# LoRA kernel: the adapter A table split before its transposes, its copies shared between ScalarE and VectorE, and a reshaped prologue, id reads and tail

A Trainium2 kernel in raw Bass, reviewed for correctness before it was run.

## The reference

~~~python
import numpy as np
import jax
import jax.numpy as jnp
def _softmax(x, axis=-1):
    return jax.nn.softmax(x, axis=axis)
def _gelu(x):
    return jax.nn.gelu(x, approximate=True)
def _silu(x):
    return jax.nn.silu(x)
def _sigmoid(x):
    return jax.nn.sigmoid(x)
def _layernorm(x, axis=-1, eps=1e-05):
    m = jnp.mean(x, axis=axis, keepdims=True)
    v = jnp.var(x, axis=axis, keepdims=True)
    return (x - m) / jnp.sqrt(v + eps)
def _scatter_add(tgt, idx, src, axis=0):
    return tgt.at[idx].add(src)
def _segment_sum(src, seg, n):
    return jax.ops.segment_sum(src, seg, n)
kernel_name = 'mk_cond_resid_d1_seqx_r4_3d6235'
def setup_inputs(seed: int=0):
    np.random.seed(seed)
    _w = jnp.asarray
    def _rec_inputs():
        import jax
        import jax.numpy as jnp
        _rk = jax.random.key(seed)
        x = -0.000125 + 0.9999 * jax.random.normal(jax.random.fold_in(_rk, 1), (64, 64, 1024), jnp.float32)
        _lenS = 64 - jax.random.randint(jax.random.fold_in(_rk, 7), (64,), 0, max(1, 64 // 4) + 1, jnp.int32)
        _lenS2 = 64 - jax.random.randint(jax.random.fold_in(_rk, 8), (64,), 0, max(1, 64 // 4) + 1, jnp.int32)
        itok_B_3_7 = jax.random.randint(jax.random.fold_in(_rk, 11), (64,), 3, 8, jnp.int32)
        return (x, itok_B_3_7)
    x, itok_B_3_7 = _rec_inputs()
    def _L0_cond_setup():
        import jax, jax.numpy as jnp
        import numpy as np
        RANK = 16
        ALPHA = 16.0
        SCALING = ALPHA / RANK
        N_ADAPTERS = 8
        IN_F = 1024
        OUT_F = 1024
        BATCH = 4
        SEQ = 512
        key = jax.random.key(seed)
        kx, ka, kb, ki = jax.random.split(key, 4)
        x = jax.random.normal(kx, (BATCH, SEQ, IN_F), dtype=jnp.float32)
        A = jax.random.normal(ka, (N_ADAPTERS, OUT_F, RANK), dtype=jnp.float32) * 0.02
        B = jax.random.normal(kb, (N_ADAPTERS, RANK, IN_F), dtype=jnp.float32) * 0.02
        adapter_ids = jax.random.randint(ki, (BATCH,), 0, N_ADAPTERS, dtype=jnp.int32)
        return {'x': x, 'A': A, 'B': B, 'adapter_ids': adapter_ids}
    _L0_cond_all = _L0_cond_setup()
    _L0_cond_in = {k: v for k, v in _L0_cond_all.items() if k in ('A', 'B')}
    del _L0_cond_all
    return {'x': x, 'itok_B_3_7': itok_B_3_7, 'L0_cond_A': _L0_cond_in['A'], 'L0_cond_B': _L0_cond_in['B']}
def reference(x, itok_B_3_7, L0_cond_A, L0_cond_B):
    import jax
    import jax.numpy as jnp
    def _L0_cond_ref(x, A, B, adapter_ids):
        import jax, jax.numpy as jnp
        import numpy as np
        RANK = 16
        ALPHA = 16.0
        SCALING = ALPHA / RANK
        N_ADAPTERS = 8
        IN_F = 1024
        OUT_F = 1024
        BATCH = 4
        SEQ = 512
        B_sel = B[adapter_ids]
        A_sel = A[adapter_ids]
        Bx = jnp.einsum('bni,bri->bnr', x, B_sel)
        out = jnp.einsum('bnr,bor->bno', Bx, A_sel)
        return out * SCALING
    x = x + _L0_cond_ref(x, L0_cond_A, L0_cond_B, itok_B_3_7)
    return x
_drawn_inputs = setup_inputs
def setup_inputs(seed=0):
    import zlib
    import numpy as np
    out = dict(_drawn_inputs(seed))
    spreads = {}
    factors = {}
    for name, (base, spread) in spreads.items():
        noise = np.random.default_rng([zlib.crc32(name.encode()), seed]).standard_normal(out[name].shape)
        drawn = base * np.exp(spread * noise) if base else spread * noise
        out[name] = jnp.asarray(drawn.astype(out[name].dtype))
    for name, factor in factors.items():
        out[name] = (out[name] * factor).astype(out[name].dtype)
    return out
~~~

## The kernel before

This version passed the check below.

~~~python
from contextlib import ExitStack
import numpy as np
import concourse.bass as bass
from concourse import mybir
def lora_kernel(nc: bass.Bass, x: bass.AP, ids: bass.AP, a_in: bass.AP, b_in: bass.AP, out: bass.AP):
    F32, F32R, I32 = mybir.dt.float32, mybir.dt.float32r, mybir.dt.int32
    ALU = mybir.AluOpType
    SEQS, SEQ, D = x.shape
    ADAPTERS, RANK, _ = b_in.shape
    P = 128
    CHUNKS = D // P
    PER_TILE = P // SEQ
    DUOS = SEQS // (2 * PER_TILE)
    DUO_SEQS = 2 * PER_TILE
    GROUP = 8
    GROUPS = DUOS // GROUP
    BANK = 512
    HALF = CHUNKS // 2
    Q = D // P
    QUAD = 2 * RANK
    K_UP = 4 * RANK
    A_PIECE = 2
    B_UNITS = 2
    A_UNITS = ADAPTERS
    UP_SHARE = (0, 2, 3, 3)
    rows = x.rearrange("s t d -> (s t) d")
    out_rows = out.rearrange("s t d -> (s t) d")
    ctx = ExitStack()
    with ctx:
        def sb(name, shape, dt=F32):
            return ctx.enter_context(nc.sbuf_tensor(name, shape, dt))
        def pb(name, shape):
            return ctx.enter_context(nc.psum_tensor(name, shape, F32))
        def sem(name):
            return ctx.enter_context(nc.semaphore(name))
        x_ring = sb("x_ring", [P, GROUP * 2 * D])
        a_nat = sb("a_nat", [P, ADAPTERS, Q, RANK])
        a_rep = sb("a_rep", [P, ADAPTERS, Q, K_UP])
        b_nat = sb("b_nat", [ADAPTERS * RANK, D])
        id_row = sb("id_row", [1, SEQS + 2 * DUO_SEQS], I32)
        b_table = sb("b_table", [P, ADAPTERS * CHUNKS * RANK])
        a_high = [sb(f"a_high{i}", [K_UP, D], F32R) for i in range(2)]
        a_table = sb("a_table", [K_UP, ADAPTERS * D], F32R)
        rest_rows = sb("rest_rows", [K_UP, 1])
        ident = sb("ident", [P, P])
        x_t = [sb(f"x_t{i}", [P, CHUNKS, 2, P]) for i in range(2)]
        b_duo = [sb(f"b_duo{i}", [P, CHUNKS, 2, PER_TILE * QUAD]) for i in range(2)]
        bx_parts = [sb(f"bx_parts{i}", [K_UP, 2, PER_TILE, P], F32R) for i in range(2)]
        t_bank = [pb(f"t_bank{i}", [P, BANK]) for i in range(2)]
        bx_bank = [pb(f"bx_bank{i}", [P, BANK]) for i in range(2)]
        y_banks = [pb(f"y_banks{i}", [P, D]) for i in range(2)]
        ids_loaded = sem("ids_loaded")
        ids_padded = sem("ids_padded")
        a_loaded = sem("a_loaded")
        b_loaded = sem("b_loaded")
        a_repeated = sem("a_repeated")
        x_loaded = [sem(f"x_loaded{i}") for i in range(GROUP)]
        stored = [sem(f"stored{i}") for i in range(GROUP)]
        ident_steps = sem("ident_steps")
        rest_steps = sem("rest_steps")
        parts_zeroed = sem("parts_zeroed")
        t_filled = sem("t_filled")
        t_copied = sem("t_copied")
        b_gathered = sem("b_gathered")
        bx_done = sem("bx_done")
        high_done = sem("high_done")
        parts_done = sem("parts_done")
        a_high_done = sem("a_high_done")
        y_filled = sem("y_filled")
        y_drained = sem("y_drained")
        block = ctx.enter_context(nc.Block())
        def x_slot(slot):
            return x_ring[:, slot * 2 * D:(slot + 1) * 2 * D].rearrange("p (t d) -> p t d", t=2)
        def duo_rows(dram, duo):
            return dram[duo * 2 * P:(duo + 1) * 2 * P, :].rearrange("(t p) d -> p t d", p=P)
        def read_ids(engine, duo, duos):
            return nc.values_load_multi_w_load_instructions(
                id_row[0:1, bass.ds((duo + 1) * DUO_SEQS, duos * DUO_SEQS)], engines=[engine.engine],
                min_val=0, max_val=ADAPTERS - 1)[1]
        @block.sync
        def _(sp):
            sp.dma_start(id_row[:, DUO_SEQS:DUO_SEQS + SEQS], ids.rearrange("(o s) -> o s", o=1)).then_inc(ids_loaded, 16)
            sp.dma_start(b_nat[:, :], b_in.rearrange("a r i -> (a r) i")).then_inc(b_loaded, 16)
            sp.dma_start(x_slot(0), duo_rows(rows, 0)).then_inc(x_loaded[0], 16)
            sp.dma_start(a_nat[:, :, :, :].rearrange("p a q r -> p a (q r)"),
                         a_in.rearrange("a (p q) r -> p a (q r)", q=Q)).then_inc(a_loaded, 16)
            for duo in range(1, GROUP):
                sp.dma_start(x_slot(duo), duo_rows(rows, duo)).then_inc(x_loaded[duo], 16)
            for duo in range(DUOS):
                slot = duo % GROUP
                sp.wait_ge(y_drained, A_UNITS + 2 * (duo + 1))
                sp.dma_start(duo_rows(out_rows, duo), x_slot(slot)).then_inc(stored[slot], 16)
                nxt = duo - 1 + GROUP
                if duo >= 1 and nxt < DUOS:
                    sp.wait_ge(stored[nxt % GROUP], 16 * (nxt // GROUP))
                    sp.dma_start(x_slot(nxt % GROUP), duo_rows(rows, nxt)).then_inc(x_loaded[nxt % GROUP], 16)
            for slot in range(GROUP):
                sp.wait_ge(stored[slot], 16 * GROUPS)
        @block.gpsimd
        def _(pool):
            nc.gpsimd.memset(id_row[:, 0:DUO_SEQS], 0).then_inc(ids_padded, 1)
            nc.gpsimd.memset(id_row[:, DUO_SEQS + SEQS:], 0).then_inc(ids_padded, 1)
            nc.gpsimd.memset(ident[:, :], 0.0).then_inc(ident_steps, 1)
            nc.gpsimd.memset(rest_rows[:, :], -1.0).then_inc(rest_steps, 1)
            pool.wait_ge(ident_steps, 1)
            nc.gpsimd.affine_select(out=ident[:, :], in_=ident[:, :], compare_op=ALU.not_equal, fill=1.0,
                                    base=0, pattern=[[-1, P]], channel_multiplier=1).then_inc(ident_steps, 1)
            for step, (first, fill) in enumerate([(3 * RANK, 0.0), (2 * RANK, -1.0), (RANK, 0.0)]):
                pool.wait_ge(rest_steps, step + 1)
                nc.gpsimd.affine_select(out=rest_rows[:, :], in_=rest_rows[:, :], compare_op=ALU.is_ge, fill=fill,
                                        base=-first, pattern=[[0, 1]], channel_multiplier=1).then_inc(rest_steps, 1)
            for i in range(2):
                nc.gpsimd.memset(bx_parts[i][:, :, :, :].bitcast(F32), 0.0).then_inc(parts_zeroed, 1)
        @block.tensor
        def _(pe):
            pe.wait_ge(ident_steps, 2)
            pe.wait_ge(b_loaded, 16)
            for unit in range(B_UNITS):
                for c in range(HALF):
                    last = nc.tensor.transpose(t_bank[unit][:, c * P:(c + 1) * P],
                                               b_nat[:, (unit * HALF + c) * P:(unit * HALF + c + 1) * P], ident[:, :])
                last.then_inc(t_filled, 1)
            for a in range(A_UNITS):
                pe.wait_ge(a_repeated, a // A_PIECE + 1)
                if a >= 2:
                    pe.wait_ge(y_drained, a - 1)
                for q in range(Q):
                    last = nc.tensor.transpose(y_banks[a % 2][0:K_UP, q * P:(q + 1) * P], a_rep[:, a, q, :], ident[:, :])
                last.then_inc(y_filled, 1)
            def transpose_unit(g, u, v):
                half, tile = v // 2, v % 2
                n = B_UNITS + 4 * (GROUP * g + u) + v
                if v == 0:
                    pe.wait_ge(x_loaded[u], 16 * (g + 1))
                pe.wait_ge(t_copied, n - 1)
                for c in range(HALF):
                    at = (u * 2 + tile) * D + (half * HALF + c) * P
                    last = nc.tensor.transpose(t_bank[v % 2][:, c * P:(c + 1) * P], x_ring[:, at:at + P], ident[:, :])
                last.then_inc(t_filled, 1)
            def down(g, u, chunks):
                duo = GROUP * g + u
                for c in chunks:
                    if c == 0:
                        pe.wait_ge(b_gathered, duo + 1)
                    if c % HALF == 0:
                        pe.wait_ge(t_copied, B_UNITS + 4 * duo + 2 * (c // HALF + 1))
                    for tile in range(2):
                        last = nc.tensor.matmul(bx_bank[u % 2][64 * tile:64 * tile + PER_TILE * QUAD, 0:P],
                                                b_duo[u % 2][:, c, tile, :], x_t[u % 2][:, c, tile, :],
                                                start=(c == 0), stop=(c == CHUNKS - 1))
                if chunks[-1] == CHUNKS - 1:
                    last.then_inc(bx_done, 1)
            def up_steps(duo, parity, adapters):
                pe.wait_ge(parts_done, duo + 1)
                for tile in range(2):
                    pe.wait_ge(y_drained, A_UNITS + 2 * duo + tile - 1)
                    for s in range(PER_TILE):
                        for h in range(D // BANK):
                            last = nc.tensor.matmul(
                                y_banks[tile][:, h * BANK:(h + 1) * BANK], bx_parts[parity][:, tile, s, :],
                                a_table[:, bass.ds(adapters[tile * PER_TILE + s] * D + h * BANK, BANK)],
                                start=(s == 0), stop=(s == PER_TILE - 1))
                            if s == PER_TILE - 1 and h == D // BANK - 1:
                                last.then_inc(y_filled, 1)
                            yield
            def step(g, u, adapters, ahead=True, behind=True):
                up = up_steps(GROUP * g + u - 1, (u - 1) % 2, adapters) if behind else iter(())
                for v in range(4):
                    if ahead:
                        transpose_unit(g + (u + 1) // GROUP, (u + 1) % GROUP, v)
                    for _ in range(UP_SHARE[v]):
                        next(up, None)
                    down(g, u, [2 * v, 2 * v + 1])
                for _ in up:
                    pass
            for v in range(4):
                transpose_unit(0, 0, v)
            pe.wait_ge(ids_loaded, 16)
            pe.wait_ge(ids_padded, 2)
            with pe.Fori(0, GROUPS) as g:
                adapters = read_ids(pe, GROUP * g - 1, GROUP)
                for u in range(GROUP):
                    own = adapters[u * DUO_SEQS:(u + 1) * DUO_SEQS]
                    if u == 0:
                        with pe.If(g):
                            step(g, u, own)
                        with pe.Else():
                            step(g, u, own, behind=False)
                    elif u == GROUP - 1:
                        with pe.If(GROUPS - 1 - g):
                            step(g, u, own)
                        with pe.Else():
                            step(g, u, own, ahead=False)
                    else:
                        step(g, u, own)
            for _ in up_steps(DUOS - 1, (DUOS - 1) % 2, read_ids(pe, DUOS - 1, 1)):
                pass
        @block.scalar
        def _(act):
            for unit in range(B_UNITS):
                act.wait_ge(t_filled, unit + 1)
                nc.scalar.copy(
                    b_table[:, :].rearrange("p (a c r) -> p c a r", a=ADAPTERS, c=CHUNKS)
                    [:, unit * HALF:(unit + 1) * HALF],
                    t_bank[unit][:, :].rearrange("p (c a r) -> p c a r", c=HALF, a=ADAPTERS)).then_inc(t_copied, 1)
            for a in range(A_UNITS):
                act.wait_ge(y_filled, a + 1)
                if a >= 2:
                    act.wait_ge(y_drained, a - 1)
                nc.scalar.copy(a_high[a % 2][:, :], y_banks[a % 2][0:K_UP, :]).then_inc(a_high_done, 1)
            act.wait_ge(ids_loaded, 16)
            act.wait_ge(ids_padded, 2)
            act.wait_ge(t_copied, B_UNITS)
            act.wait_ge(parts_zeroed, 2)
            def prepare(g, u, adapters):
                for k in range(DUO_SEQS):
                    tile, s = k // PER_TILE, k % PER_TILE
                    source = b_table[:, bass.ds(adapters[k] * (CHUNKS * RANK), CHUNKS * RANK)]
                    last = nc.scalar.copy(
                        b_duo[u % 2][:, :, tile, s * QUAD:(s + 1) * QUAD].rearrange("p c (e r) -> p c e r", e=2),
                        source.rearrange("p (c r) -> p c r", c=CHUNKS).unsqueeze(2)
                        .to_broadcast([P, CHUNKS, 2, RANK]))
                    if k == DUO_SEQS - 1:
                        last.then_inc(b_gathered, 1)
                    half, tile = k // 2, k % 2
                    act.wait_ge(t_filled, B_UNITS + 4 * (GROUP * g + u) + k + 1)
                    nc.scalar.copy(x_t[u % 2][:, half * HALF:(half + 1) * HALF, tile, :],
                                   t_bank[k % 2][:, :].rearrange("p (c n) -> p c n", c=HALF)).then_inc(t_copied, 1)
            def split_high(g, u):
                duo = GROUP * g + u
                act.wait_ge(bx_done, duo + 1)
                act.wait_ge(y_filled, A_UNITS + 2 * duo - 2)
                for k in range(DUO_SEQS):
                    tile, s = k // PER_TILE, k % PER_TILE
                    last = nc.scalar.copy(bx_parts[u % 2][0:QUAD, tile, s, s * SEQ:(s + 1) * SEQ],
                                          bx_bank[u % 2][64 * tile + QUAD * s:64 * tile + QUAD * (s + 1),
                                                         s * SEQ:(s + 1) * SEQ])
                last.then_inc(high_done, 1)
            prepare(0, 0, read_ids(act, 0, 1))
            with act.Fori(0, GROUPS) as g:
                adapters = read_ids(act, GROUP * g + 1, GROUP)
                for u in range(GROUP):
                    own = adapters[u * DUO_SEQS:(u + 1) * DUO_SEQS]
                    if u < GROUP - 1:
                        prepare(g, u + 1, own)
                    else:
                        with act.If(GROUPS - 1 - g):
                            prepare(g + 1, 0, own)
                    split_high(g, u)
        @block.vector
        def _(dve):
            dve.wait_ge(a_loaded, 16)
            for a in range(0, ADAPTERS, A_PIECE):
                nc.vector.tensor_copy(
                    a_rep[:, a:a + A_PIECE, :, :].rearrange("p a q (e r) -> p (a q) e r", r=RANK),
                    a_nat[:, a:a + A_PIECE, :, :].rearrange("p a q r -> p (a q) r").unsqueeze(2)
                    .to_broadcast([P, A_PIECE * Q, K_UP // RANK, RANK])).then_inc(a_repeated, 1)
            dve.wait_ge(rest_steps, 4)
            for a in range(A_UNITS):
                dve.wait_ge(a_high_done, a + 1)
                nc.vector.scalar_tensor_tensor(
                    a_table[:, a * D:(a + 1) * D].rearrange("k (p q) -> k q p", q=Q),
                    a_high[a % 2][:, :].rearrange("k (q p) -> k q p", q=Q), rest_rows[:, 0:1],
                    y_banks[a % 2][0:K_UP, :].rearrange("k (q p) -> k q p", q=Q),
                    op0=ALU.mult, op1=ALU.add).then_inc(y_drained, 1)
            def split_rest(duo, parity):
                dve.wait_ge(high_done, duo + 1)
                for k in range(DUO_SEQS):
                    tile, s = k // PER_TILE, k % PER_TILE
                    cols = slice(s * SEQ, (s + 1) * SEQ)
                    last = nc.vector.tensor_tensor(
                        bx_parts[parity][QUAD:2 * QUAD, tile, s, cols],
                        bx_bank[parity][64 * tile + QUAD * s:64 * tile + QUAD * (s + 1), cols],
                        bx_parts[parity][0:QUAD, tile, s, cols], ALU.subtract)
                last.then_inc(parts_done, 1)
            def add_x(duo, slot):
                for tile in range(2):
                    dve.wait_ge(y_filled, A_UNITS + 2 * duo + tile + 1)
                    here = x_ring[:, bass.ds(slot * (2 * D) + tile * D, D)]
                    nc.vector.tensor_tensor(here, y_banks[tile][:, :], here, ALU.add).then_inc(y_drained, 1)
            with dve.Fori(0, GROUPS) as g:
                with dve.Fori(0, GROUP // 2) as two:
                    for parity in range(2):
                        slot = two * 2 + parity
                        split_rest(g * GROUP + slot, parity)
                        add_x(g * GROUP + slot, slot)
def kernel(x, itok_B_3_7, L0_cond_A, L0_cond_B):
    import concourse.bacc as bacc
    from concourse.bass_utils import run_bass_kernel_spmd
    nc = bacc.Bacc("TRN2", target_bir_lowering=False, num_devices=1)
    arrays, args = {}, []
    for name, a in (("x", x), ("ids", itok_B_3_7), ("A", L0_cond_A), ("B", L0_cond_B)):
        a = np.ascontiguousarray(a)
        arrays[f"in_{name}"] = a
        args.append(nc.dram_tensor(f"in_{name}", a.shape, mybir.dt.from_np(a.dtype), kind="ExternalInput").ap())
    out = nc.dram_tensor("out_y", x.shape, mybir.dt.float32, kind="ExternalOutput").ap()
    lora_kernel(nc, *args, out)
    return run_bass_kernel_spmd(nc, [arrays], core_ids=[0]).results[0]["out_y"]
~~~

## The change

The change shortens the start and the end of the kernel. A is split once into rounded high and rest parts in its natural layout, so each transposed adapter only needs a copy into `a_table`. VectorE copies the even adapters and ScalarE the odd ones, while TensorE interleaves those units with the first x transposes. Adapter ids are read one duo at a time, all up-projection matmuls move to the later half of a step, and the last duo is stored as two half transfers.

~~~diff
--- before.py
+++ after.py
@@ -18,12 +18,12 @@
     HALF = CHUNKS // 2
     Q = D // P
     QUAD = 2 * RANK
     K_UP = 4 * RANK
-    A_PIECE = 2
     B_UNITS = 2
     A_UNITS = ADAPTERS
-    UP_SHARE = (0, 2, 3, 3)
+    A_EVEN = A_UNITS // 2
+    UP_SHARE = (0, 0, 4, 4)
     rows = x.rearrange("s t d -> (s t) d")
     out_rows = out.rearrange("s t d -> (s t) d")
     ctx = ExitStack()
     with ctx:
@@ -34,15 +34,13 @@
         def sem(name):
             return ctx.enter_context(nc.semaphore(name))
         x_ring = sb("x_ring", [P, GROUP * 2 * D])
         a_nat = sb("a_nat", [P, ADAPTERS, Q, RANK])
-        a_rep = sb("a_rep", [P, ADAPTERS, Q, K_UP])
+        a_parts = sb("a_parts", [P, ADAPTERS * Q, 4, RANK], F32R)
         b_nat = sb("b_nat", [ADAPTERS * RANK, D])
         id_row = sb("id_row", [1, SEQS + 2 * DUO_SEQS], I32)
         b_table = sb("b_table", [P, ADAPTERS * CHUNKS * RANK])
-        a_high = [sb(f"a_high{i}", [K_UP, D], F32R) for i in range(2)]
         a_table = sb("a_table", [K_UP, ADAPTERS * D], F32R)
-        rest_rows = sb("rest_rows", [K_UP, 1])
         ident = sb("ident", [P, P])
         x_t = [sb(f"x_t{i}", [P, CHUNKS, 2, P]) for i in range(2)]
         b_duo = [sb(f"b_duo{i}", [P, CHUNKS, 2, PER_TILE * QUAD]) for i in range(2)]
         bx_parts = [sb(f"bx_parts{i}", [K_UP, 2, PER_TILE, P], F32R) for i in range(2)]
@@ -52,64 +50,63 @@
         ids_loaded = sem("ids_loaded")
         ids_padded = sem("ids_padded")
         a_loaded = sem("a_loaded")
         b_loaded = sem("b_loaded")
-        a_repeated = sem("a_repeated")
+        a_split = sem("a_split")
         x_loaded = [sem(f"x_loaded{i}") for i in range(GROUP)]
         stored = [sem(f"stored{i}") for i in range(GROUP)]
+        last_stored = [sem(f"last_stored{i}") for i in range(2)]
         ident_steps = sem("ident_steps")
-        rest_steps = sem("rest_steps")
         parts_zeroed = sem("parts_zeroed")
         t_filled = sem("t_filled")
         t_copied = sem("t_copied")
         b_gathered = sem("b_gathered")
         bx_done = sem("bx_done")
         high_done = sem("high_done")
         parts_done = sem("parts_done")
-        a_high_done = sem("a_high_done")
+        a_odd_copied = sem("a_odd_copied")
         y_filled = sem("y_filled")
         y_drained = sem("y_drained")
         block = ctx.enter_context(nc.Block())
         def x_slot(slot):
             return x_ring[:, slot * 2 * D:(slot + 1) * 2 * D].rearrange("p (t d) -> p t d", t=2)
         def duo_rows(dram, duo):
             return dram[duo * 2 * P:(duo + 1) * 2 * P, :].rearrange("(t p) d -> p t d", p=P)
-        def read_ids(engine, duo, duos):
+        def read_ids(engine, duo):
             return nc.values_load_multi_w_load_instructions(
-                id_row[0:1, bass.ds((duo + 1) * DUO_SEQS, duos * DUO_SEQS)], engines=[engine.engine],
+                id_row[0:1, bass.ds((duo + 1) * DUO_SEQS, DUO_SEQS)], engines=[engine.engine],
                 min_val=0, max_val=ADAPTERS - 1)[1]
         @block.sync
         def _(sp):
             sp.dma_start(id_row[:, DUO_SEQS:DUO_SEQS + SEQS], ids.rearrange("(o s) -> o s", o=1)).then_inc(ids_loaded, 16)
-            sp.dma_start(b_nat[:, :], b_in.rearrange("a r i -> (a r) i")).then_inc(b_loaded, 16)
-            sp.dma_start(x_slot(0), duo_rows(rows, 0)).then_inc(x_loaded[0], 16)
             sp.dma_start(a_nat[:, :, :, :].rearrange("p a q r -> p a (q r)"),
                          a_in.rearrange("a (p q) r -> p a (q r)", q=Q)).then_inc(a_loaded, 16)
-            for duo in range(1, GROUP):
+            sp.dma_start(b_nat[:, :], b_in.rearrange("a r i -> (a r) i")).then_inc(b_loaded, 16)
+            for duo in range(GROUP):
                 sp.dma_start(x_slot(duo), duo_rows(rows, duo)).then_inc(x_loaded[duo], 16)
-            for duo in range(DUOS):
+            for duo in range(DUOS - 1):
                 slot = duo % GROUP
-                sp.wait_ge(y_drained, A_UNITS + 2 * (duo + 1))
+                sp.wait_ge(y_drained, A_EVEN + 2 * (duo + 1))
                 sp.dma_start(duo_rows(out_rows, duo), x_slot(slot)).then_inc(stored[slot], 16)
                 nxt = duo - 1 + GROUP
                 if duo >= 1 and nxt < DUOS:
                     sp.wait_ge(stored[nxt % GROUP], 16 * (nxt // GROUP))
                     sp.dma_start(x_slot(nxt % GROUP), duo_rows(rows, nxt)).then_inc(x_loaded[nxt % GROUP], 16)
-            for slot in range(GROUP):
+            for tile in range(2):
+                sp.wait_ge(y_drained, A_EVEN + 2 * (DUOS - 1) + tile + 1)
+                sp.dma_start(duo_rows(out_rows, DUOS - 1)[:, tile, :],
+                             x_slot(GROUP - 1)[:, tile, :]).then_inc(last_stored[tile], 16)
+            for slot in range(GROUP - 1):
                 sp.wait_ge(stored[slot], 16 * GROUPS)
+            for tile in range(2):
+                sp.wait_ge(last_stored[tile], 16)
         @block.gpsimd
         def _(pool):
             nc.gpsimd.memset(id_row[:, 0:DUO_SEQS], 0).then_inc(ids_padded, 1)
-            nc.gpsimd.memset(id_row[:, DUO_SEQS + SEQS:], 0).then_inc(ids_padded, 1)
             nc.gpsimd.memset(ident[:, :], 0.0).then_inc(ident_steps, 1)
-            nc.gpsimd.memset(rest_rows[:, :], -1.0).then_inc(rest_steps, 1)
             pool.wait_ge(ident_steps, 1)
             nc.gpsimd.affine_select(out=ident[:, :], in_=ident[:, :], compare_op=ALU.not_equal, fill=1.0,
                                     base=0, pattern=[[-1, P]], channel_multiplier=1).then_inc(ident_steps, 1)
-            for step, (first, fill) in enumerate([(3 * RANK, 0.0), (2 * RANK, -1.0), (RANK, 0.0)]):
-                pool.wait_ge(rest_steps, step + 1)
-                nc.gpsimd.affine_select(out=rest_rows[:, :], in_=rest_rows[:, :], compare_op=ALU.is_ge, fill=fill,
-                                        base=-first, pattern=[[0, 1]], channel_multiplier=1).then_inc(rest_steps, 1)
             for i in range(2):
                 nc.gpsimd.memset(bx_parts[i][:, :, :, :].bitcast(F32), 0.0).then_inc(parts_zeroed, 1)
         @block.tensor
         def _(pe):
@@ -119,14 +116,17 @@
                 for c in range(HALF):
                     last = nc.tensor.transpose(t_bank[unit][:, c * P:(c + 1) * P],
                                                b_nat[:, (unit * HALF + c) * P:(unit * HALF + c + 1) * P], ident[:, :])
                 last.then_inc(t_filled, 1)
-            for a in range(A_UNITS):
-                pe.wait_ge(a_repeated, a // A_PIECE + 1)
+            def a_unit(a):
+                if a == 0:
+                    pe.wait_ge(a_split, 3)
                 if a >= 2:
-                    pe.wait_ge(y_drained, a - 1)
+                    pe.wait_ge(a_odd_copied if a % 2 else y_drained, a // 2)
                 for q in range(Q):
-                    last = nc.tensor.transpose(y_banks[a % 2][0:K_UP, q * P:(q + 1) * P], a_rep[:, a, q, :], ident[:, :])
+                    last = nc.tensor.transpose(
+                        y_banks[a % 2][0:K_UP, q * P:(q + 1) * P],
+                        a_parts[:, a * Q + q, :, :].rearrange("p e r -> p (e r)").bitcast(F32), ident[:, :])
                 last.then_inc(y_filled, 1)
             def transpose_unit(g, u, v):
                 half, tile = v // 2, v % 2
                 n = B_UNITS + 4 * (GROUP * g + u) + v
@@ -152,9 +152,9 @@
                     last.then_inc(bx_done, 1)
             def up_steps(duo, parity, adapters):
                 pe.wait_ge(parts_done, duo + 1)
                 for tile in range(2):
-                    pe.wait_ge(y_drained, A_UNITS + 2 * duo + tile - 1)
+                    pe.wait_ge(y_drained, A_EVEN + 2 * duo + tile - 1)
                     for s in range(PER_TILE):
                         for h in range(D // BANK):
                             last = nc.tensor.matmul(
                                 y_banks[tile][:, h * BANK:(h + 1) * BANK], bx_parts[parity][:, tile, s, :],
@@ -172,48 +172,55 @@
                         next(up, None)
                     down(g, u, [2 * v, 2 * v + 1])
                 for _ in up:
                     pass
+            a_unit(0)
+            a_unit(1)
             for v in range(4):
                 transpose_unit(0, 0, v)
+                a_unit(2 + v)
+            for a in range(6, A_UNITS):
+                a_unit(a)
             pe.wait_ge(ids_loaded, 16)
-            pe.wait_ge(ids_padded, 2)
+            pe.wait_ge(ids_padded, 1)
             with pe.Fori(0, GROUPS) as g:
-                adapters = read_ids(pe, GROUP * g - 1, GROUP)
                 for u in range(GROUP):
-                    own = adapters[u * DUO_SEQS:(u + 1) * DUO_SEQS]
                     if u == 0:
+                        own = read_ids(pe, GROUP * g - 1)
                         with pe.If(g):
                             step(g, u, own)
                         with pe.Else():
-                            step(g, u, own, behind=False)
+                            step(g, u, None, behind=False)
+                            pe.wait_ge(a_odd_copied, A_UNITS - A_EVEN)
                     elif u == GROUP - 1:
                         with pe.If(GROUPS - 1 - g):
                             step(g, u, own)
                         with pe.Else():
                             step(g, u, own, ahead=False)
                     else:
                         step(g, u, own)
-            for _ in up_steps(DUOS - 1, (DUOS - 1) % 2, read_ids(pe, DUOS - 1, 1)):
+                    if u < GROUP - 1:
+                        own = read_ids(pe, GROUP * g + u)
+            for _ in up_steps(DUOS - 1, (DUOS - 1) % 2, read_ids(pe, DUOS - 1)):
                 pass
         @block.scalar
         def _(act):
+            act.wait_ge(a_loaded, 16)
+            nc.scalar.copy(a_parts[:, :, 0, :], a_nat[:, :, :, :].rearrange("p a q r -> p (a q) r")).then_inc(a_split, 1)
             for unit in range(B_UNITS):
                 act.wait_ge(t_filled, unit + 1)
                 nc.scalar.copy(
                     b_table[:, :].rearrange("p (a c r) -> p c a r", a=ADAPTERS, c=CHUNKS)
                     [:, unit * HALF:(unit + 1) * HALF],
                     t_bank[unit][:, :].rearrange("p (c a r) -> p c a r", c=HALF, a=ADAPTERS)).then_inc(t_copied, 1)
-            for a in range(A_UNITS):
+            def copy_a(a):
                 act.wait_ge(y_filled, a + 1)
-                if a >= 2:
-                    act.wait_ge(y_drained, a - 1)
-                nc.scalar.copy(a_high[a % 2][:, :], y_banks[a % 2][0:K_UP, :]).then_inc(a_high_done, 1)
+                nc.scalar.copy(a_table[:, a * D:(a + 1) * D].rearrange("k (p q) -> k q p", q=Q),
+                               y_banks[a % 2][0:K_UP, :].rearrange("k (q p) -> k q p", q=Q)).then_inc(a_odd_copied, 1)
             act.wait_ge(ids_loaded, 16)
-            act.wait_ge(ids_padded, 2)
             act.wait_ge(t_copied, B_UNITS)
             act.wait_ge(parts_zeroed, 2)
-            def prepare(g, u, adapters):
+            def prepare(g, u, adapters, a_after={}):
                 for k in range(DUO_SEQS):
                     tile, s = k // PER_TILE, k % PER_TILE
                     source = b_table[:, bass.ds(adapters[k] * (CHUNKS * RANK), CHUNKS * RANK)]
                     last = nc.scalar.copy(
@@ -225,8 +232,10 @@
                     half, tile = k // 2, k % 2
                     act.wait_ge(t_filled, B_UNITS + 4 * (GROUP * g + u) + k + 1)
                     nc.scalar.copy(x_t[u % 2][:, half * HALF:(half + 1) * HALF, tile, :],
                                    t_bank[k % 2][:, :].rearrange("p (c n) -> p c n", c=HALF)).then_inc(t_copied, 1)
+                    if k in a_after:
+                        copy_a(a_after[k])
             def split_high(g, u):
                 duo = GROUP * g + u
                 act.wait_ge(bx_done, duo + 1)
                 act.wait_ge(y_filled, A_UNITS + 2 * duo - 2)
@@ -235,35 +244,31 @@
                     last = nc.scalar.copy(bx_parts[u % 2][0:QUAD, tile, s, s * SEQ:(s + 1) * SEQ],
                                           bx_bank[u % 2][64 * tile + QUAD * s:64 * tile + QUAD * (s + 1),
                                                          s * SEQ:(s + 1) * SEQ])
                 last.then_inc(high_done, 1)
-            prepare(0, 0, read_ids(act, 0, 1))
+            own = read_ids(act, 0)
+            copy_a(1)
+            prepare(0, 0, own, {1: 3, 3: 5})
+            copy_a(7)
             with act.Fori(0, GROUPS) as g:
-                adapters = read_ids(act, GROUP * g + 1, GROUP)
                 for u in range(GROUP):
-                    own = adapters[u * DUO_SEQS:(u + 1) * DUO_SEQS]
                     if u < GROUP - 1:
-                        prepare(g, u + 1, own)
+                        prepare(g, u + 1, read_ids(act, GROUP * g + u + 1))
                     else:
                         with act.If(GROUPS - 1 - g):
-                            prepare(g + 1, 0, own)
+                            prepare(g + 1, 0, read_ids(act, GROUP * g + u + 1))
                     split_high(g, u)
         @block.vector
         def _(dve):
-            dve.wait_ge(a_loaded, 16)
-            for a in range(0, ADAPTERS, A_PIECE):
-                nc.vector.tensor_copy(
-                    a_rep[:, a:a + A_PIECE, :, :].rearrange("p a q (e r) -> p (a q) e r", r=RANK),
-                    a_nat[:, a:a + A_PIECE, :, :].rearrange("p a q r -> p (a q) r").unsqueeze(2)
-                    .to_broadcast([P, A_PIECE * Q, K_UP // RANK, RANK])).then_inc(a_repeated, 1)
-            dve.wait_ge(rest_steps, 4)
-            for a in range(A_UNITS):
-                dve.wait_ge(a_high_done, a + 1)
-                nc.vector.scalar_tensor_tensor(
-                    a_table[:, a * D:(a + 1) * D].rearrange("k (p q) -> k q p", q=Q),
-                    a_high[a % 2][:, :].rearrange("k (q p) -> k q p", q=Q), rest_rows[:, 0:1],
-                    y_banks[a % 2][0:K_UP, :].rearrange("k (q p) -> k q p", q=Q),
-                    op0=ALU.mult, op1=ALU.add).then_inc(y_drained, 1)
+            dve.wait_ge(a_split, 1)
+            nc.vector.tensor_tensor(a_parts[:, :, 1, :], a_nat[:, :, :, :].rearrange("p a q r -> p (a q) r"),
+                                    a_parts[:, :, 0, :], ALU.subtract).then_inc(a_split, 1)
+            dve.wait_ge(a_split, 2)
+            nc.vector.tensor_copy(a_parts[:, :, 2:4, :], a_parts[:, :, 0:2, :]).then_inc(a_split, 1)
+            for a in range(0, A_UNITS, 2):
+                dve.wait_ge(y_filled, a + 1)
+                nc.vector.tensor_copy(a_table[:, a * D:(a + 1) * D].rearrange("k (p q) -> k q p", q=Q),
+                                      y_banks[a % 2][0:K_UP, :].rearrange("k (q p) -> k q p", q=Q)).then_inc(y_drained, 1)
             def split_rest(duo, parity):
                 dve.wait_ge(high_done, duo + 1)
                 for k in range(DUO_SEQS):
                     tile, s = k // PER_TILE, k % PER_TILE
~~~

## The check

The check is the build for the chip, then a run in the instruction-level simulator with its race detector on. The run must end, and the outputs must be finite and agree with the reference within bounds. The ways it can end:

A. it passes
B. a data race: two accesses to the same memory (SBUF, PSUM or DRAM) that nothing orders, a PSUM bank conflict among them
C. a semaphore race: a wait that different increments can meet, or an increment or clear that is not ordered with a wait and can change what the wait sees
D. deadlock or hang: instructions wait on each other for ever, whether the build finds the cycle, the simulator stops, or the run times out
E. NaN or inf turns up in an output or on the way
F. wrong values: finite, but they differ from the reference by more than the check allows
G. a read of memory that was never written or still holds another tile's data, or an access out of bounds
H. the build refuses the kernel: no space, an operand or instruction that the hardware rules do not allow, or a check of the builder such as low-precision accumulation
I. the chip stops the program with an error

## The review, before the run

Sizes: 16 duos, `GROUPS` = 2, 8 adapters, `A_EVEN` = 4. SBUF needs about 153 KiB per partition. PSUM needs 2 + 2 + 4 = 8 banks.

**Split of A.** ScalarE waits for `a_loaded` and writes part 0. VectorE waits `a_split` 1 and writes part 1. It then waits `a_split` 2 for its own result and copies parts 0:2 to 2:4. TensorE waits 3. Each increment is ordered behind the previous wait, so no wait can be met by another increment. The rows become high, rest, high, rest, which is what the old `rest_rows` mask (0, -1, 0, -1) produced. The float32 transpose moves values already rounded to F32R, so writing them to `a_table` loses nothing. The column map `p*8+q` is unchanged.

**Prologue, checked for a cycle.**
- TensorE order is B0, B1, a0, a1, x0, a2, x1, a3, x2, a4, x3, a5, a6, a7.
- ScalarE order is B0, B1, a1, x0, x1, a3, x2, x3, a5, a7.
- a3 needs `a_odd_copied` 1 (from a1). a5 needs 2, and ScalarE's a3 copy comes right after x1. a7 needs 3, from a5 after x3.
- Even units need `y_drained` 1, 2, 3 from VectorE copies of a0, a2, a4.
- x2 needs `t_copied` 3 and x3 needs 4. Both are given before the ScalarE copies that follow them.
- Every wait is met by something earlier, so there is no cycle.

**First up-projection into `y_banks`: least trusted.** For duo 0, tile 0, `pe.wait_ge(y_drained, A_EVEN + 2 * duo + tile - 1)` asks for 3, but adapter 6 in `y_banks[0]` is the fourth even drain. This wait alone does not protect the bank, nor adapter 6's part of `a_table`. The line before it, `pe.wait_ge(parts_done, duo + 1)`, does. `parts_done` is raised by VectorE's `split_rest`, which follows the adapter 6 copy on the same in-order engine. The passing version already used one increment on the last of four VectorE subtracts to cover all four, so completion in order is accepted here.

Tile 1 uses `y_banks[1]`, last read by ScalarE for adapter 7. `pe.wait_ge(a_odd_copied, A_UNITS - A_EVEN)` in the `Else` runs at g = 0, before any up matmul, and also covers the odd table entries.

For later duos the previous drain of tile t is increment 4 + 2(d-1) + t + 1 = 4 + 2d + t - 1, exactly what is waited for.

**Moved up matmuls.** `UP_SHARE` sums to 8, the number of yields. Up of d-1 still finishes within step d. Therefore `bx_bank` reuse by `down` at d+1 stays behind `parts_done`, and `bx_parts` reuse stays behind `y_filled >= 8 + 2*duo - 2`.

**Id reads.** TensorE reads 8g-1 at u = 0, then 8g+u after step u, which is the duo of the next `behind`. ScalarE reads 8g+u+1 for the duo it prepares. The highest columns actually read are 64:68, so the removed tail memset is not missed. The front padding read at g = 0 is ordered by `ids_padded` 1. The untaken branch would end at column 72, which is the tensor's size.

**Stores.** `y_drained` ends at 4 + 32 = 36. The halves wait 35 and 36, and tile 0's store touches different bytes from the tile 1 add. Slots 0 to 6 reach `stored` 32. Slot 7's first store is awaited before its reload, and its second is covered by `last_stored`.

**Other checks.** `y_filled` still counts 8 adapter units, so the waits based on `A_UNITS` remain right. VectorE's read of `a_nat` is ordered through ScalarE's wait on the DMA. The VectorE subtract's two SBUF inputs both start at partition 0, in one quadrant, as the Trainium skill's VectorE page asks. Every byte of `a_parts` is written before the transposes. The dynamic `y_drained` wait values stay positive at g = 0 (4 - 2 - 1 = 1).

A: 89%, B: 4%, C: 1%, D: 2%, E: 0.5%, F: 1%, G: 0.5%, H: 1.5%, I: 0.5%

Forecast: A

## The result

The version passed the check.

## An earlier try

An earlier version of this change deadlocked:

~~~text
DeadlockException: Deadlock detected!
simulate(): machine quiescent with 42 timeline(s) still parked — deadlock:
  core 0 I-1872: parked on SemWait { wait: SyncWait { sync_type: semaphore, id: 132, ant_name: Some("y_filled"), wait_mode: sem_ge_imm, wait_value: Some(6), wait_reg: None }, receive_overhead_ns: 8 }
  core 0 I-205: parked on DeviceAcquire { device: Engine { engine: PE, component: WAIT_STAGE }, role: OTHER, parts: DeviceParts { mask: 65535, mode: 0 } }
  core 0 I-205: parked on SemWait { wait: SyncWait { sync_type: semaphore, id: 126, ant_name: Some("t_copied"), wait_mode: sem_ge_imm, wait_value: Some(4), wait_reg: None }, receive_overhead_ns: 29 }
  core 0 I-206: parked on DeviceAcquire { device: Engine { engine: PE, component: WAIT_STAGE }, role: OTHER, parts: DeviceParts { mask: 65535, mode: 0 } }
  core 0 I-207: parked on DeviceAcquire { device: Engine { engine: PE, component: WAIT_STAGE }, role: OTHER, parts: DeviceParts { mask: 65535, mode: 0 } }
  core 0 I-208: parked on DeviceAcquire { device: Engine { engine: PE, component: WAIT_STAGE }, role: OTHER, parts: DeviceParts { mask: 65535, mode: 0 } }
[cut]
~~~

From that version to this one:

~~~diff
--- before.py
+++ after.py
@@ -219,10 +219,8 @@
             act.wait_ge(ids_loaded, 16)
             act.wait_ge(t_copied, B_UNITS)
             act.wait_ge(parts_zeroed, 2)
-            def prepare(g, u, adapters, adapters_beside=()):
+            def prepare(g, u, adapters, a_after={}):
                 for k in range(DUO_SEQS):
-                    if k < len(adapters_beside):
-                        copy_a(adapters_beside[k])
                     tile, s = k // PER_TILE, k % PER_TILE
                     source = b_table[:, bass.ds(adapters[k] * (CHUNKS * RANK), CHUNKS * RANK)]
                     last = nc.scalar.copy(
@@ -235,6 +233,8 @@
                     act.wait_ge(t_filled, B_UNITS + 4 * (GROUP * g + u) + k + 1)
                     nc.scalar.copy(x_t[u % 2][:, half * HALF:(half + 1) * HALF, tile, :],
                                    t_bank[k % 2][:, :].rearrange("p (c n) -> p c n", c=HALF)).then_inc(t_copied, 1)
+                    if k in a_after:
+                        copy_a(a_after[k])
             def split_high(g, u):
                 duo = GROUP * g + u
                 act.wait_ge(bx_done, duo + 1)
@@ -247,7 +247,8 @@
                 last.then_inc(high_done, 1)
             own = read_ids(act, 0)
             copy_a(1)
-            prepare(0, 0, own, range(3, A_UNITS, 2))
+            prepare(0, 0, own, {1: 3, 3: 5})
+            copy_a(7)
             with act.Fori(0, GROUPS) as g:
                 for u in range(GROUP):
                     if u < GROUP - 1:
~~~

## Why

The riskiest place is the prologue, and the earlier try decides what matters there. Two in-order engines, TensorE and ScalarE, trade two resources: the two `t_bank` buffers and `y_banks[1]`, while VectorE drains `y_banks[0]`.

TensorE's code order, the same in both versions, is B0, B1, a0, a1, x0, a2, x1, a3, x2, a4, x3, a5, a6, a7, where x0 to x3 are the units of `transpose_unit(0, 0, v)`. Unit x3 has n = 2 + 3 = 5, so `pe.wait_ge(t_copied, n - 1)` asks for 4. The fourth increment is ScalarE's copy of x1.

In the earlier try `prepare(0, 0, own, range(3, A_UNITS, 2))` called `copy_a` at the top of trips k = 0, 1, 2. ScalarE's order was therefore B0, B1, a1, a3, x0, a5, x1, a7, x2, x3. On TensorE, x3 stands before a5. On ScalarE, the copy of a5 stands before the copy of x1. ScalarE waited for `y_filled` 6, which a5 raises, while TensorE waited at x3 for `t_copied` 4, which the x1 copy raises. The log shows both values parked. Other waits carry the same values (`down`, `split_high`), but they come later in their engines' code.

Now `{1: 3, 3: 5}` with the call after the x copy gives ScalarE a1, x0, x1, a3, x2, x3, a5, a7. The x1 copy precedes every wait that needs x3 to have run. Counted out, it was a5 ahead of x1 that closed the cycle. With a3 ahead of x0, TensorE can still reach a3, since x0 and x1 need only `t_copied` 1 and 2.

**Drain counts.** Of the adapter copies, only the even ones now raise `y_drained`, so it stands at 4 before the first add and ends at 36. Had the waits kept `A_UNITS`, duo 0 tile 0 would ask for 7 before any add could raise it past 4, and the kernel would hang (not run).

**First up-projection.** `pe.wait_ge(y_drained, A_EVEN + 2 * duo + tile - 1)` gives 3 for duo 0, tile 0, one less than adapter 6's drain. `pe.wait_ge(parts_done, duo + 1)` closes the gap, because `split_rest` follows the adapter 6 copy on VectorE. For tile 1, `pe.wait_ge(a_odd_copied, A_UNITS - A_EVEN)` covers adapter 7 in `y_banks[1]` and the odd entries of `a_table`. The chain `high_done` to `parts_done` also reaches back past `copy_a(7)` on ScalarE, so that wait may be more than is needed (not run without it).

**Tail.** `stored[GROUP - 1]` now reaches only 16, because duo 15 uses `last_stored`. The loop `for slot in range(GROUP - 1):` matches this. Keeping `range(GROUP)` would wait for 32 for ever (not run).

**Values.** `a_parts` holds high, rest, high, rest. `bx_parts` holds high in rows 0 to 31 and rest in rows 32 to 63, each duplicated by rank. The four products of high and rest are therefore all summed once. Copying the parts in the order high, high, rest, rest would sum high times high and rest times rest twice and lose the cross terms (not run).

The evidence is one pass and one deadlock whose log is cut. It does not separate the redundant orderings from the needed ones, and it shows no timing.

## On a chip

The pass leaves open whether `parts_done`, raised by a later VectorE instruction, also covers the adapter 6 copy and its writes on silicon. The Trainium skill's page "VectorE: DVE Perf Modes" says that the flush between VectorE operations is not a data-visibility fence, while its page "PSUM — Partial Sum Buffer" calls the VectorE queue strict FIFO. That `parts_done` carries this load is read from the code; no chip run is shown.

## The review in hindsight

The review forecast A and was right. The step that decided it was writing both queues out: "ScalarE order is B0, B1, a1, x0, x1, a3, x2, x3, a5, a7." Set against TensorE's order, this is enough to rule out the cycle in which the earlier try stopped.

The sentence that should have carried the proof is loose: "x2 needs `t_copied` 3 and x3 needs 4. Both are given before the ScalarE copies that follow them." It does not say which copies. The fact that matters is that ScalarE's copy of x1, which raises `t_copied` to 4, precedes its copy of a5, because TensorE places x3 before a5. The order it listed does contain that fact.

It named the `y_drained` wait of duo 0, tile 0 as least trusted and worked it out correctly: 3 is asked, adapter 6 is the fourth drain, and `parts_done` covers the rest. The checks of the moved matmuls, the id columns and the two half stores agree with the pass.

## What to carry to other kernels

When work is interleaved on two in-order engines that exchange more than one buffer, write both queues as lists and give every wait the position of the increment that meets it. Between the deadlock above and the pass, the printed diff only moves ScalarE's adapter copies relative to its x copies; the TensorE code did not change. When a wait's count falls short of what a buffer needs, find the other wait that covers it or add one, and check on a chip's terms what that wait's completion implies.
